# Four-layer graph neural network on sixteen graphs of 512 nodes

A Trainium2 kernel in raw Bass, and a series of changes to it. Each change is traced through the code, then its result is given.

The kernel runs sixteen graphs through an attention layer, a relational layer, a convolution and a Laplacian layer, with normalisations between them. Each compute engine runs its own `step(p, g, n)`, which works on up to three neighbouring graphs: two steps fill the pipeline, a loop of seven trips holds two steps each, and two more drain it. The sync engine loads `adj_in` and `x_in` into buffers chosen by graph parity and stores `y_out`. PSUM is divided into `early_t` and `early_a` for the newest graph and the four banks of `late_a` for the later layers. Order between engines comes from semaphores that count upwards over all graphs, with the thresholds computed by `th`, `all` and `loaded` of `Graph`.

## The inputs

The reference program's inputs, by name, type and shape:

~~~text
x: float32 [16, 512, 128]
adj: float32 [16, 512, 512]
nodemask: float32 [16, 512]
L0_gnn_W: float32 [128, 4, 32]
L0_gnn_a_src: float32 [4, 32]
L0_gnn_a_dst: float32 [4, 32]
L0_gnn_bias: float32 [128]
L1_gnn_W: float32 [7, 144, 128]
L1_gnn_W_edges: float32 [7, 16]
L1_gnn_b: float32 [512, 128]
L2_gnn_W: float32 [128, 128]
L2_gnn_b: float32 [128]
L3_gnn_gamma: float32 [128]
L3_gnn_beta: float32 [128]
L3_gnn_W_self: float32 [128, 128]
L3_gnn_W_neigh: float32 [128, 128]
~~~

## The kernel

This version passes the check below. Parts that the changes do not touch are left out, as marked.

~~~python
from contextlib import ExitStack
import concourse.bass as bass
from concourse import mybir
fp32 = mybir.dt.float32
f32r = mybir.dt.float32r
bf16 = mybir.dt.bfloat16
ALU = mybir.AluOpType
ACT = mybir.ActivationFunctionType
AX = mybir.AxisListType
GRAPHS, N, F = 16, 512, 128
P = 128
T = N // P
HEADS = 4
HF = F // HEADS
GRP = HF + 1
VAL = 2 * GRP
RELS, REL = 7, 16
ORDER = (0, 1, 3, 4, 2, 5, 6)
PARTS = 3
LN_EPS, DEG_EPS = 1e-5, 1e-8
SLOPE, SHIFT, EDGE = 0.2, 64.0, 0.5
ACT_SET = "natural_log_exp_and_others"
class Graph:
    def __init__(self, off, it=None):
        self.off, self.it, self.par = off, it, off % 2
    def number(self):
        return self.off if self.it is None else self.it * 2 + self.off
    def th(self, k, per):
        rest = per * self.off + k
        return rest if self.it is None else self.it * (2 * per) + rest
    def all(self, per):
        return self.th(per, per)
    def loaded(self):
        rest = 16 * (self.off // 2 + 1)
        return rest if self.it is None else self.it * 16 + rest
    def has(self, n):
        return self.it is not None or self.off >= n
    def before(self, n):
        return Graph(self.off - n, self.it)
def of_graph(piece):
    return lambda g: None if g is None else piece(g)
def graph_kernel(nc, x, adj, nodemask, w0, a_src, a_dst, bias0, w1, w_edges, b1, w2, b2,
                 gamma, beta, w_self, w_neigh, out):
    ctx = ExitStack()
    with ctx:
        def sb(name, shape, dt=fp32):
            return ctx.enter_context(nc.sbuf_tensor(name, shape, dt))
        def sem(name):
            return ctx.enter_context(nc.semaphore(name))
# ... lines 50 to 92 left out
        h0 = sb("h0", [P, T, F])
        h0t = sb("h0t", [P, N])
        mask = sb("mask", [P, T, N], bf16)
        nmask = sb("nmask", [P, T, N], bf16)
        hv = sb("hv", [P, T, F])
        sd = sb("sd", [P, T, 2, HEADS])
        smax_p = sb("smax_p", [P, HEADS])
        smax_t = sb("smax_t", [HEADS, 1])
        neg_s = sb("neg_s", [P, T, HEADS])
        s_rel = sb("s_rel", [P, T, HEADS])
        d_top = sb("d_top", [P, T, HEADS])
        d_low = sb("d_low", [P, T, HEADS])
        a2 = sb("a2", [P, T, HEADS])
        val = sb("val", [P, T, HEADS, VAL])
        rest = sb("rest", [P, T, HEADS, VAL])
        parts = [sb(f"part{i}", [P, T, HEADS, VAL], bf16) for i in range(PARTS)]
        pos = [sb(f"pos{i}", [P, T, N], bf16) for i in range(2)]
        low = sb("low", [P, T, 2, GRP])
        num = sb("num", [P, T, HEADS, GRP])
# ... lines 112 to 149 left out
        sp = sb("sp", [P, T, F])
        early_t = [ctx.enter_context(nc.psum_tensor(f"early_t{i}", [P, N], fp32)) for i in range(2)]
        early_a = ctx.enter_context(nc.psum_tensor("early_a", [P, 2, 512], fp32))
        late_a = [ctx.enter_context(nc.psum_tensor(f"late_a{i}", [P, 2, 512], fp32)) for i in range(2)]
        bank = [late_a[0][:, 0, :], late_a[0][:, 1, :], late_a[1][:, 0, :], late_a[1][:, 1, :]]
        gate_dve = sem("gate_dve")
        s_const = sem("s_const")
        s_adj = [sem(f"s_adj{i}") for i in range(2)]
        s_x = [sem(f"s_x{i}") for i in range(2)]
        s_store = sem("s_store")
        s_pool = sem("s_pool")
        s_setup = sem("s_setup")
        s_setup_pe = sem("s_setup_pe")
        s_rows = sem("s_rows")
        adj_ps = sem("adj_ps")
        adj_sb = sem("adj_sb")
        row_sum = sem("row_sum")
# ... lines 167 to 178 left out
        h0t_sb = sem("h0t_sb")
        proj_ps = sem("proj_ps")
        hv_ok = sem("hv_ok")
        sd_ok = sem("sd_ok")
        negs_ok = sem("negs_ok")
        smaxp_ok = sem("smaxp_ok")
        smaxp_ps = sem("smaxp_ps")
        smaxt_ok = sem("smaxt_ok")
        smax_ps = sem("smax_ps")
        rel_ok = sem("rel_ok")
        b_ok = sem("b_ok")
        val_ok = sem("val_ok")
        hi_ok = sem("hi_ok")
        rest_ok = sem("rest_ok")
        mid_ok = sem("mid_ok")
        lo_ok = sem("lo_ok")
        dbc_ps = sem("dbc_ps")
        pos_ok = sem("pos_ok")
        pos_used = sem("pos_used")
        low_ok = sem("low_ok")
        num_ok = sem("num_ok")
        mean_ps = sem("mean_ps")
        end0 = sem("end0")
# ... lines 202 to 236 left out
        CONST_LOADS = 13 + RELS
        block = ctx.enter_context(nc.Block())
        def run_steps(eng, step):
            step(None, None, Graph(0))
            step(None, Graph(0), Graph(1))
            with eng.Fori(0, (GRAPHS - 2) // 2) as it:
                for u in range(2):
                    step(Graph(u, it), Graph(1 + u, it), Graph(2 + u, it))
            step(Graph(GRAPHS - 2), Graph(GRAPHS - 1), None)
            step(Graph(GRAPHS - 1), None, None)
        @block.sync
        def _(sync):
            def load(g):
                if g.has(2):
                    sync.wait_ge(h1t_ps, g.before(2).th(3, 3))
                sync.dma_start(adj_in[g.par][:, :, :], adj[bass.ts(g.number(), 1), :, :].rearrange(
                    "g (t p) m -> p (g t) m", p=P)).then_inc(s_adj[g.par], 16)
                if g.has(2):
                    sync.wait_ge(xb_ok, g.before(2).all(1))
                if g.has(2):
                    sync.wait_ge(cen0, g.before(2).all(1))
                sync.dma_start(x_in[g.par][:, :, :], x[bass.ts(g.number(), 1), :, :].rearrange(
                    "g (t p) f -> p (g t) f", p=P)).then_inc(s_x[g.par], 16)
            def store(g):
                sync.wait_ge(y_ok, g.all(1))
                sync.dma_start(out[bass.ts(g.number(), 1), :, :].rearrange(
                    "g (t p) f -> p (g t) f", p=P), y_out[:, :, :]).then_inc(s_store, 16)
            load(Graph(0))
            load(Graph(1))
            with nc.sync.Fori(0, (GRAPHS - 2) // 2) as it:
                for u in range(2):
                    load(Graph(2 + u, it))
                    store(Graph(u, it))
            store(Graph(GRAPHS - 2))
            store(Graph(GRAPHS - 1))
            sync.wait_ge(s_store, 16 * GRAPHS)
        @block.gpsimd
        def _(pool):
            nc.gpsimd.memset(ident[:], 0.0).then_inc(s_pool, 1)
            pool.wait_ge(s_pool, 1)
            nc.gpsimd.affine_select(out=ident[:], in_=ident[:], compare_op=ALU.not_equal, fill=1.0,
                                    base=0, pattern=[[-1, P]], channel_multiplier=1).then_inc(s_pool, 1)
            nc.gpsimd.memset(half_neg[:], -0.5).then_inc(s_pool, 1)
            pool.wait_ge(s_pool, 3)
            @of_graph
            def add_bias(g):
                pool.wait_ge(s_x[g.par], g.loaded())
                if g.has(2):
                    pool.wait_ge(end0, g.before(2).all(7))
                nc.gpsimd.tensor_tensor(xb[g.par][:], x_in[g.par][:], bias0_bc[:].unsqueeze(1).broadcast_to([P, T, F]),
                                        ALU.add).then_inc(xb_ok, 1)
            @of_graph
            def rstd_0(g):
                pool.wait_ge(bn0, g.all(3))
                nc.gpsimd.tensor_tensor(rstd0[:], ve0[:], half_neg[:, 0:T], ALU.pow).then_inc(pow0, 1)
            @of_graph
            def degrees(g):
                pool.wait_ge(deg_in, g.all(3))
                nc.gpsimd.tensor_tensor(deg_pow[g.par][:].rearrange("p a t -> p (a t)"),
                                        deg[g.par][:].rearrange("p a t -> p (a t)"),
                                        half_neg[:], ALU.pow).then_inc(deg_out, 1)
            @of_graph
            def values(g):
                pool.wait_ge(b_ok, g.th(1, 2))
                pool.wait_ge(hv_ok, g.all(1))
                if g.has(1):
                    pool.wait_ge(rest_ok, g.before(1).all(1))
                for k in range(2):
                    last = nc.gpsimd.tensor_tensor(
                        val[:, :, :, k * GRP:k * GRP + HF],
                        hv[:].rearrange("p t (h f) -> p t h f", h=HEADS),
                        val[:, :, :, k * GRP + HF:k * GRP + GRP].broadcast_to([P, T, HEADS, HF]), ALU.mult)
                last.then_inc(val_ok, 1)
            def rstd(k):
                @of_graph
                def piece(g):
                    pool.wait_ge(bnl, g.th(12 if k == 3 else 3 * k, 12))
                    nc.gpsimd.tensor_tensor(rstdl[:], (ve4 if k == 3 else vel)[:], half_neg[:, 0:T], ALU.pow).then_inc(powl, 1)
                return piece
            @of_graph
            def add_b1(g):
                pool.wait_ge(end0, g.all(7))
                if g.has(1):
                    pool.wait_ge(x2_ok, g.before(1).all(1))
                nc.gpsimd.tensor_tensor(x1b[:], x1[g.par][:], b1_sb[:], ALU.add).then_inc(x1b_ok, 1)
            pool.wait_ge(s_const, 16 * CONST_LOADS)
            def step(p, g, n):
                rstd_0(n)
                add_bias(n)
                add_b1(g)
                values(n)
                rstd(2)(g)
                degrees(n)
                rstd(3)(g)
                rstd(1)(n)
            run_steps(nc.gpsimd, step)
        @block.scalar
        def _(act):
# ... lines 335 to 352 left out
            for n, r in enumerate(ORDER):
                act.dma_start(w1_sb[:, n, :], w1[r, 0:F, :]).then_inc(s_const, 16)
            act.dma_start(edge_t[:], w_edges.rearrange("r d -> d r"), allow_slow_non_contiguous=True).then_inc(s_rows, 16)
            act.wait_ge(s_setup, 5)
            cuts = ((0, 0, 2), (1, 0, 2), (0, 0, 2), (0, 2, 4), (1, 2, 4), (0, 2, 4), (0, 4, 7), (1, 4, 7))
            for row, (part, lo, hi) in enumerate(cuts):
                act.dma_start(c_rows[row:row + 1, lo * F:hi * F].bitcast(fp32),
                              c_split[0:1, part, lo * F:hi * F].bitcast(fp32)).then_inc(s_rows, 16)
            def scaled(dst, src, scale, func=ACT.Copy):
                for t in range(T):
                    last = nc.scalar.activation(dst[:, t, :], src[:, t, :], func, scale=scale[:, t:t + 1])
                return last
            @of_graph
            def adjacency(g):
                for t in range(T):
                    act.wait_ge(adj_ps, g.th(t + 1, T))
                    if t == 0:
                        if g.has(2):
                            act.wait_ge(g3_ps, g.before(2).all(1))
                        if g.has(2):
                            act.wait_ge(cols_ok, g.before(2).all(2))
                        if g.has(2):
                            act.wait_ge(deg_in, g.before(2).all(3))
                    nc.scalar.activation(adj_tr[g.par][:, t, :], early_t[t % 2][:], ACT.Copy,
                                         accum_out=sums[g.par][:, 0, t:t + 1]).then_inc(adj_sb, 1)
            @of_graph
            def row_sums(g):
                act.wait_ge(s_adj[g.par], g.loaded())
                if g.has(1):
                    act.wait_ge(row_sum, g.before(1).all(1))
                for t in range(T):
                    last = nc.scalar.activation(junk[:, t, :], adj_in[g.par][:, t, :], ACT.Copy,
                                                accum_out=sums[g.par][:, 1, t:t + 1])
                last.then_inc(row_sum, 1)
            @of_graph
            def hidden0(g):
                act.wait_ge(pow0, g.all(1))
                act.wait_ge(cen0, g.all(1))
                if g.has(1):
                    act.wait_ge(h0t_ps, g.before(1).all(1))
                scaled(h0, g0, rstd0).then_inc(h0_ok, 1)
            @of_graph
            def h0_transposed(g):
                act.wait_ge(h0t_ps, g.all(1))
                if g.has(1):
                    act.wait_ge(proj_ps, g.before(1).all(1))
                nc.scalar.copy(h0t[:], early_t[0][:]).then_inc(h0t_sb, 1)
            @of_graph
            def projected(g):
                act.wait_ge(proj_ps, g.all(1))
                if g.has(1):
                    act.wait_ge(val_ok, g.before(1).all(1))
                    act.wait_ge(mean_ps, g.before(1).all(1))
                act.wait_ge(sd_ok, g.all(1))
                nc.scalar.copy(hv[:].rearrange("p (a b) f -> p a b f", a=2),
                               early_a[:, :, 0:272].rearrange("p a (b c) -> p a b c", b=2)[:, :, :, 0:F]
                               ).then_inc(hv_ok, 1)
            @of_graph
            def no_edges(g):
                act.wait_ge(edges, g.all(1))
                if g.has(1):
                    act.wait_ge(pos_used, g.before(1).all(HEADS))
                nc.scalar.mul(nmask[:], mask[:], -1.0).then_inc(nedges, 1)
            @of_graph
            def weights(g):
                act.wait_ge(rel_ok, g.th(1, 2))
                if g.has(1):
                    act.wait_ge(rest_ok, g.before(1).all(1))
                nc.scalar.activation(val[:, :, :, HF], s_rel[:], ACT.Exp, bias=shift_c[:, 0:1])
                nc.scalar.activation(val[:, :, :, GRP + HF], s_rel[:], ACT.Exp, bias=shift_c[:, 0:1],
                                     scale=SLOPE).then_inc(b_ok, 1)
                act.wait_ge(rel_ok, g.all(2))
                if g.has(1):
                    act.wait_ge(num_ok, g.before(1).all(2))
                nc.scalar.activation(a2[:], d_low[:], ACT.Exp).then_inc(b_ok, 1)
            @of_graph
            def part_hi(g):
                act.wait_ge(val_ok, g.all(1))
                if g.has(1):
                    act.wait_ge(pos_used, g.before(1).all(HEADS))
                nc.scalar.copy(parts[0][:], val[:]).then_inc(hi_ok, 1)
            @of_graph
            def part_mid(g):
                act.wait_ge(rest_ok, g.all(1))
                nc.scalar.copy(parts[1][:], rest[:]).then_inc(mid_ok, 1)
            @of_graph
            def sums_across(g):
                act.wait_ge(sums_ps, g.all(1))
                if g.has(1):
                    act.wait_ge(hw_ps, g.before(1).all(T))
                nc.scalar.copy(sum_rows[:], bank[3][0:8, :]).then_inc(sums_sb, 1)
            @of_graph
            def hidden1(g):
                act.wait_ge(powl, g.th(1, 3))
                act.wait_ge(cenl, g.th(1, 3))
                if g.has(1):
                    act.wait_ge(h1t_ps, g.before(1).all(3))
                scaled(h1, gl, rstdl).then_inc(hl, 1)
            def operand(k, dst):
                @of_graph
                def piece(g):
                    act.wait_ge(h1t_ps, g.th(k + 1, 3))
                    nc.scalar.copy(dst[:], bank[k]).then_inc(h1t_sb, 1)
                return piece
            @of_graph
            def hidden2(g):
                act.wait_ge(powl, g.th(2, 3))
                act.wait_ge(cenl, g.th(2, 3))
                if g.has(1):
                    act.wait_ge(h2t_ps, g.before(1).all(1))
                scaled(h2, gl, rstdl).then_inc(hl, 1)
            @of_graph
            def h2_transposed(g):
                act.wait_ge(h2t_ps, g.all(1))
                nc.scalar.copy(h2t[:], bank[0]).then_inc(h2t_sb, 1)
            @of_graph
            def conv_in(g):
                act.wait_ge(lin2_ok, g.all(1))
                scaled(y2, lin2, deg_pow[g.par][:, 0, :]).then_inc(y2_ok, 1)
            @of_graph
            def conv_out(g):
                act.wait_ge(ay2_ps, g.all(1))
                nc.scalar.copy(ay2t[:], bank[2]).then_inc(ay2_sb, 1)
            @of_graph
            def conv_relu(g):
                act.wait_ge(back_ps, g.all(1))
                if g.has(1):
                    act.wait_ge(x3_ok, g.before(1).all(1))
                scaled(r2, bank[3].rearrange("p (t f) -> p t f", t=T), scales[g.par][:, 2, :],
                       ACT.Relu).then_inc(r2_ok, 1)
            @of_graph
            def laplace_in(g):
                act.wait_ge(xn_ok, g.all(1))
                scaled(z3, xn, scales[g.par][:, 1, :]).then_inc(z3_ok, 1)
            @of_graph
            def xn_transposed(g):
                act.wait_ge(xnt_ps, g.all(1))
                nc.scalar.copy(xnt[:], bank[0]).then_inc(xnt_sb, 1)
            @of_graph
            def laplace_out(g):
                act.wait_ge(g3_ps, g.all(1))
                nc.scalar.copy(g3t[:], bank[1]).then_inc(g3_sb, 1)
            @of_graph
            def laplace_scaled(g):
                act.wait_ge(p3_ps, g.all(1))
                if g.has(1):
                    act.wait_ge(pre_ok, g.before(1).all(1))
                scaled(p2, bank[3].rearrange("p (t f) -> p t f", t=T), scales[g.par][:, 0, :]
                       ).then_inc(p2_ok, 1)
            @of_graph
            def softplus(g):
                act.wait_ge(pre_ok, g.all(1))
                nc.scalar.activation(mag[:], pre[:], ACT.Abs).then_inc(soft, 1)
                act.wait_ge(soft, g.th(1, 3))
                nc.scalar.activation(ex[:], mag[:], ACT.Exp, scale=-1.0).then_inc(soft, 1)
                act.wait_ge(soft, g.th(2, 3))
                nc.scalar.activation(lg[:], ex[:], ACT.Ln, bias=1.0).then_inc(soft, 1)
            act.wait_ge(s_setup, 4)
            def step(p, g, n):
                adjacency(n)
                sums_across(g)
                operand(0, h1t)(g)
                hidden0(n)
                h0_transposed(n)
                operand(1, aht)(g)
                projected(n)
                weights(n)
                operand(2, atht)(g)
                no_edges(n)
                part_hi(n)
                part_mid(n)
                softplus(p)
                row_sums(n)
# ... lines 526 to 537 left out
        def _(dve):
            V = nc.vector
# ... lines 540 to 542 left out
            for i in range(2):
                last = V.memset(sum_cols[i][:, :, 6:8].bitcast(fp32), 1.0)
            last.then_inc(s_setup, 1)
            dve.wait_ge(s_const, 16 * CONST_LOADS)
            V.tensor_tensor(wa_tmp[:], a_bc[:], w0c[:, 0:F].unsqueeze(1).broadcast_to([P, 2, F]), ALU.mult
                            ).then_inc(s_setup, 1)
            V.tensor_tensor(w3_sum[:], w3_self[:], w3_neigh[:], ALU.add)
            dve.wait_ge(s_setup, 2)
            V.tensor_reduce(w0c[:, F:F + 2 * HEADS], wa_tmp[:].rearrange("p a (h f) -> p (a h) f", h=HEADS),
                            AX.X, ALU.add)
# ... lines 553 to 555 left out
            V.tensor_copy(c_row[:].rearrange("p r f -> p (r f)"),
                          early_a[0:1, :, :].rearrange("p a n -> p (a n)")[:, 0:RELS * F]).then_inc(s_setup, 1)
            dve.wait_ge(s_setup, 3)
            c_flat = c_row[:].rearrange("p r f -> p (r f)")
            V.tensor_copy(c_split[:, 0, :], c_flat).then_inc(s_setup, 1)
            dve.wait_ge(s_setup, 4)
            V.tensor_tensor(c_split[:, 1, :], c_flat, c_split[:, 0, :].bitcast(fp32), ALU.subtract
                            ).then_inc(s_setup, 1)
            def norm(src, g, stats, mv, ve, cen, relu, bn, per, k, cen_sig):
                for t in range(T):
# ... lines 566 to 583 left out
            def norm0(g):
                dve.wait_ge(s_x[g.par], g.loaded())
                if g.has(1):
                    dve.wait_ge(h0_ok, g.before(1).all(1))
                norm(x_in[g.par], g, st0, mv0, ve0, g0, True, bn0, 3, 0, cen0)
            @of_graph
            def edge_mask(g):
                dve.wait_ge(adj_sb, g.all(T))
                if g.has(1):
                    dve.wait_ge(nedges, g.before(1).all(1))
                if g.has(1):
                    dve.wait_ge(pos_ok, g.before(1).all(HEADS))
                V.tensor_scalar(mask[:], adj_tr[g.par][:], EDGE, None, ALU.is_gt).then_inc(edges, 1)
            @of_graph
            def degrees(g):
# ... lines 599 to 612 left out
                for a, o in ((1, 0), (0, 3)):
                    last = V.tensor_copy(cols[:, :, o:o + 2], sums[g.par][:, a, :].unsqueeze(2).broadcast_to([P, T, 2]))
                last.then_inc(cols_ok, 1)
                dve.wait_ge(cols_ok, g.th(1, 2))
                for a, o in ((1, 0), (0, 3)):
                    last = V.tensor_tensor(cols[:, :, o + 2], sums[g.par][:, a, :],
                                           cols[:, :, o].bitcast(fp32), ALU.subtract)
                last.then_inc(cols_ok, 1)
            @of_graph
            def scores(g):
                dve.wait_ge(proj_ps, g.all(1))
                if g.has(1):
                    dve.wait_ge(b_ok, g.before(1).all(2))
                if g.has(1):
                    dve.wait_ge(pos_ok, g.before(1).all(HEADS))
                if g.has(1):
                    dve.wait_ge(dbc_ps, g.before(1).all(HEADS))
                proj = early_a[:, :, 0:272].rearrange("p a (b c) -> p a b c", b=2)
                V.tensor_copy(sd[:].rearrange("p (a b) k h -> p a b (k h)", a=2), proj[:, :, :, F:F + 8]
                              ).then_inc(sd_ok, 1)
                dve.wait_ge(sd_ok, g.all(1))
                V.tensor_reduce(smax_p[:], sd[:, :, 0, :].rearrange("p t h -> p h t"), AX.X, ALU.max
                                ).then_inc(smaxp_ok, 1)
                V.tensor_scalar(neg_s[:], sd[:, :, 0, :], -1.0, None, ALU.mult).then_inc(negs_ok, 1)
            @of_graph
            def node_scales(g):
                dve.wait_ge(deg_out, g.all(1))
                sc, dp, zd = scales[g.par], deg_pow[g.par], zero_deg[g.par]
                V.tensor_tensor(sc[:, 0, :], zd[:, 0, :], dp[:, 1, :], ALU.subtract)
                V.tensor_tensor(sc[:, 1, :], dp[:, 2, :], zd[:, 1, :], ALU.subtract)
                V.tensor_tensor(sc[:, 2, :], dp[:, 0, :],
                                mask_t[:, bass.ts(g.number(), 1), :].rearrange("p g t -> p (g t)"), ALU.mult
                                ).then_inc(deg_ok, 1)
            @of_graph
            def top_score(g):
                dve.wait_ge(smaxp_ps, g.all(1))
                V.tensor_reduce(smax_t[:], early_a[0:HEADS, 0, 0:P], AX.X, ALU.max).then_inc(smaxt_ok, 1)
            @of_graph
            def weights(g):
                dve.wait_ge(smax_ps, g.all(1))
                top = early_a[:, 1, 0:HEADS].unsqueeze(1).broadcast_to([P, T, HEADS])
                V.tensor_tensor(s_rel[:], sd[:, :, 0, :], top, ALU.subtract)
                V.tensor_tensor(d_top[:], sd[:, :, 1, :], top, ALU.add).then_inc(rel_ok, 1)
                dve.wait_ge(rel_ok, g.th(1, 2))
                V.tensor_scalar(d_low[:], d_top[:], SLOPE - 1.0, 0.0, ALU.mult, ALU.min).then_inc(rel_ok, 1)
            @of_graph
            def part_rest(g):
                dve.wait_ge(hi_ok, g.all(1))
                if g.has(1):
                    dve.wait_ge(mid_ok, g.before(1).all(1))
                V.tensor_tensor(rest[:], val[:], parts[0][:], ALU.subtract).then_inc(rest_ok, 1)
            @of_graph
            def part_lo(g):
                dve.wait_ge(mid_ok, g.all(1))
                if g.has(1):
                    dve.wait_ge(pos_used, g.before(1).all(HEADS))
                V.tensor_tensor(parts[2][:], rest[:], parts[1][:], ALU.subtract).then_inc(lo_ok, 1)
            def head(h):
                @of_graph
                def piece(g):
                    dve.wait_ge(dbc_ps, g.th(h + 1, HEADS))
                    dve.wait_ge(edges, g.all(1))
                    dve.wait_ge(negs_ok, g.all(1))
                    if h >= 2:
                        dve.wait_ge(pos_used, g.th(h - 1, HEADS))
                    elif g.has(1):
                        dve.wait_ge(pos_used, g.before(1).th(h + 3, HEADS))
                    for t in range(T):
                        last = V.scalar_tensor_tensor(pos[h % 2][:, t, :], early_t[(h + 1) % 2][:],
                                                      neg_s[:, t, h:h + 1], mask[:, t, :],
                                                      ALU.is_gt, ALU.mult)
                    last.then_inc(pos_ok, 1)
                return piece
            def pair(g, q):
                dve.wait_ge(pos_used, g.th(2 * q + 2, HEADS))
                dve.wait_ge(b_ok, g.all(2))
                if q == 0:
                    if g.has(1):
# ... lines 691 to 706 left out
            def attention(g):
                pair(g, 1)
                dve.wait_ge(num_ok, g.all(2))
                V.tensor_scalar(empty[:], num[:, :, :, HF], 0.0, None, ALU.is_equal).then_inc(end0, 1)
                dve.wait_ge(end0, g.th(1, 7))
                V.tensor_tensor(den[:], num[:, :, :, HF], empty[:], ALU.add).then_inc(end0, 1)
                dve.wait_ge(mean_ps, g.all(1))
                V.tensor_tensor(xe[:].rearrange("p t (h f) -> p t h f", h=HEADS),
                                early_t[1][:, 0:F].rearrange("p (h f) -> p h f", h=HEADS).unsqueeze(1).broadcast_to(
                                    [P, T, HEADS, HF]),
                                empty[:].unsqueeze(3).broadcast_to([P, T, HEADS, HF]), ALU.mult).then_inc(end0, 1)
                dve.wait_ge(end0, g.th(2, 7))
                V.reciprocal(rden[:], den[:]).then_inc(end0, 1)
# ... lines 720 to 730 left out
            def norm1(g):
                dve.wait_ge(end0, g.all(7))
                if g.has(1):
                    dve.wait_ge(xg_ok, g.before(1).all(1))
                norm(x1[g.par], g, stl, mvl, vel, gl, True, bnl, 12, 0, cenl)
            def largest(t):
                @of_graph
                def piece(g):
                    dve.wait_ge(hw_ps, g.th(t + 1, T))
                    V.tensor_reduce(best[:, t, :], late_a[t % 2][:].rearrange("p a n -> p (a n)")[:, 0:RELS * F]
                                    .rearrange("p (r f) -> p f r", f=F), AX.X, ALU.max).then_inc(best_ok, 1)
                return piece
            @of_graph
            def residual1(g):
                dve.wait_ge(best_ok, g.all(T))
                dve.wait_ge(x1b_ok, g.all(1))
                V.tensor_tensor(x2[:], best[:], x1b[:], ALU.add).then_inc(x2_ok, 1)
            @of_graph
            def norm2(g):
                dve.wait_ge(x2_ok, g.all(1))
                dve.wait_ge(hl, g.th(1, 2))
                norm(x2, g, stl, mvl, vel, gl, True, bnl, 12, 1, cenl)
            @of_graph
            def conv(g):
                dve.wait_ge(lin2_ps, g.all(1))
                if g.has(1):
                    dve.wait_ge(y2_ok, g.before(1).all(1))
                V.tensor_tensor(lin2[:], bank[1].rearrange("p (t f) -> p t f", t=T),
                                b2_bc[:].unsqueeze(1).broadcast_to([P, T, F]), ALU.add).then_inc(lin2_ok, 1)
            @of_graph
            def residual2(g):
                dve.wait_ge(r2_ok, g.all(1))
                V.tensor_tensor(x3[:], x2[:], r2[:], ALU.add).then_inc(x3_ok, 1)
            @of_graph
            def norm3(g):
                dve.wait_ge(x3_ok, g.all(1))
                dve.wait_ge(hl, g.th(2, 2))
                norm(x3, g, stl, mvl, vel, gl, True, bnl, 12, 2, cenl)
            @of_graph
            def norm4(g):
# ... lines 771 to 779 left out
                dve.wait_ge(bnl, g.th(11, 12))
                V.scalar_tensor_tensor(ve4[:], vel[:], LN_EPS, mv4[:, :, 1], ALU.mult, ALU.add).then_inc(bnl, 1)
                for t in range(T):
                    last = V.scalar_tensor_tensor(xg[:, t, :], gl[:, t, :], mv4[:, t, 0:1], gamma_bc[:],
# ... lines 784 to 797 left out
            def laplace(g):
                dve.wait_ge(p2_ok, g.all(1))
                if g.has(1):
                    dve.wait_ge(s_store, g.before(1).all(16))
                if g.has(1):
                    dve.wait_ge(soft, g.before(1).all(3))
                V.tensor_tensor(pre[:], p2[:], bank[2].rearrange("p (t f) -> p t f", t=T), ALU.add
                                ).then_inc(pre_ok, 1)
            @of_graph
            def softplus(g):
                dve.wait_ge(soft, g.all(3))
                dve.wait_ge(pre_ok, g.all(1))
                V.scalar_tensor_tensor(sp[:], pre[:], 0.0, lg[:], ALU.max, ALU.add).then_inc(sp_ok, 1)
                dve.wait_ge(sp_ok, g.all(1))
                V.tensor_tensor(y_out[:], sp[:], x3[:], ALU.add).then_inc(y_ok, 1)
            def step(p, g, n):
                norm0(n)
                edge_mask(n)
                scores(n)
                head(0)(n)
                top_score(n)
                weights(n)
                head(1)(n)
                largest(0)(g)
                part_rest(n)
                largest(1)(g)
                part_lo(n)
# ... lines 825 to 845 left out
        def _(pe):
# ... lines 847 to 850 left out
            tr(early_t[0][:, 0:P], w2_in[:], ident[:])
            tr(early_t[0][:, P:P + GRAPHS * T], mask_in[:], ident[0:GRAPHS * T, 0:GRAPHS * T])
            for n, r in enumerate(ORDER):
                last = mm(early_a[0:1, n // 4, (n % 4) * F:(n % 4 + 1) * F], edge_t[:, r:r + 1], w1_edge[:, r, :],
                          start=True, stop=True)
            last.then_inc(s_setup_pe, 1)
            pe.wait_ge(s_setup, 3)
            @of_graph
            def adjacency(g):
                pe.wait_ge(s_adj[g.par], g.loaded())
                for t in range(T):
                    if t == 0:
                        if g.has(1):
                            pe.wait_ge(pos_ok, g.before(1).th(HEADS, HEADS))
                    elif t == 1:
                        if g.has(1):
                            pe.wait_ge(end0, g.before(1).th(3, 7))
                    else:
                        pe.wait_ge(adj_sb, g.th(t - 1, T))
                    for i in range(T):
                        last = tr(early_t[t % 2][:, i * P:(i + 1) * P], adj_in[g.par][:, i, t * P:(t + 1) * P],
                                  ident[:])
                    last.then_inc(adj_ps, 1)
            @of_graph
            def h0_transposed(g):
                pe.wait_ge(adj_sb, g.th(3, T))
                pe.wait_ge(h0_ok, g.all(1))
                for t in range(T):
                    last = tr(early_t[0][:, t * P:(t + 1) * P], h0[:, t, :], ident[:])
                last.then_inc(h0t_ps, 1)
            @of_graph
            def project(g):
                pe.wait_ge(h0t_sb, g.all(1))
                if g.has(1):
                    pe.wait_ge(num_ok, g.before(1).all(2))
                for t in range(T):
                    last = mm(early_a[:, t // 2, (t % 2) * 136:(t % 2 + 1) * 136], h0t[:, t * P:(t + 1) * P], w0c[:],
                              start=True, stop=True)
                last.then_inc(proj_ps, 1)
            def head(h):
                @of_graph
                def piece(g):
                    if h < 2:
                        spread(g, h + 2)
                    q, hh = h // 2, h % 2
                    if hh == 0:
                        pe.wait_ge(lo_ok, g.all(1))
                        if q == 0:
                            pe.wait_ge(hv_ok, g.all(1))
                            pe.wait_ge(nedges, g.all(1))
                        else:
                            pe.wait_ge(num_ok, g.th(q, 2))
                        for i in range(T):
                            for t in range(T):
                                for n in range(PARTS):
                                    o = (i % 2) * 2 * VAL
                                    mm(early_a[:, i // 2, o:o + 2 * VAL].rearrange("p (h v) -> p h v", h=2)[:, :, GRP:VAL],
                                       nmask[:, t, i * P:(i + 1) * P], parts[n][:, t, 2 * q:2 * q + 2, GRP:VAL],
                                       start=(i % 2 == 0 and t == 0 and n == 0), stop=False, skip_group_check=True)
                    pe.wait_ge(pos_ok, g.th(h + 1, HEADS))
                    for i in range(T):
                        o = ((i % 2) * 2 + hh) * VAL
                        for t in range(T):
                            for n in range(PARTS):
                                last = mm(early_a[:, i // 2, o:o + VAL], pos[h % 2][:, t, i * P:(i + 1) * P],
                                          parts[n][:, t, h, :], start=False,
                                          stop=(i % 2 == 1 and hh == 1 and t == T - 1 and n == PARTS - 1),
                                          skip_group_check=True)
                    last.then_inc(pos_used, 1)
                return piece
            @of_graph
            def spread01(g):
                pe.wait_ge(sd_ok, g.all(1))
                spread(g, 0)
                spread(g, 1)
            @of_graph
            def top_rows(g):
                pe.wait_ge(smaxp_ok, g.all(1))
                pe.wait_ge(hv_ok, g.all(1))
                tr(early_a[0:HEADS, 0, 0:P], smax_p[:], ident[:]).then_inc(smaxp_ps, 1)
            @of_graph
            def top_all(g):
                pe.wait_ge(smaxt_ok, g.all(1))
                mm(early_a[:, 1, 0:HEADS], smax_t[:, 0:1].broadcast_to([HEADS, P]), ident[0:HEADS, 0:HEADS],
                   start=True, stop=True).then_inc(smax_ps, 1)
            def spread(g, h):
                if h == 0:
                    pe.wait_ge(adj_sb, g.all(T))
                elif h == 1:
                    pe.wait_ge(h0t_sb, g.all(1))
                else:
                    pe.wait_ge(pos_ok, g.th(h - 1, HEADS))
                for i in range(T):
                    last = tr(early_t[(h + 1) % 2][:, i * P:(i + 1) * P],
                              sd[:, i, 1, h:h + 1].broadcast_to([P, P]), ident[:])
                last.then_inc(dbc_ps, 1)
            @of_graph
            def finish(g):
                pe.wait_ge(pos_ok, g.th(3, HEADS))
                for t in range(T):
                    last = mm(early_t[1][:, 0:F], mean_w[:], hv[:, t, :], start=(t == 0), stop=(t == T - 1))
                last.then_inc(mean_ps, 1)
            @of_graph
            def norm1(g):
                pe.wait_ge(cols_ok, g.all(2))
                if g.has(1):
                    pe.wait_ge(p2_ok, g.before(1).all(1))
                for t in range(T):
                    last = tr(bank[3][0:8, t * P:(t + 1) * P], sum_cols[g.par][:, t, :].bitcast(fp32), ident[:])
                last.then_inc(sums_ps, 1)
                pe.wait_ge(hl, g.th(1, 2))
                if g.has(1):
                    pe.wait_ge(xnt_sb, g.before(1).all(1))
                for t in range(T):
                    last = tr(bank[0][:, t * P:(t + 1) * P], h1[:, t, :], ident[:])
                last.then_inc(h1t_ps, 1)
                if g.has(1):
                    pe.wait_ge(pre_ok, g.before(1).all(1))
                pe.wait_ge(adj_sb, g.all(T))
                for t in range(T):
                    last = mm(bank[1], h1[:, t, :], adj_tr[g.par][:, t, :], start=(t == 0), stop=(t == T - 1))
                last.then_inc(h1t_ps, 1)
            @of_graph
            def norm1_tr(g):
                for t in range(T):
                    last = mm(bank[2], h1[:, t, :], adj_in[g.par][:, t, :], start=(t == 0), stop=(t == T - 1))
                last.then_inc(h1t_ps, 1)
            @of_graph
            def relations(g):
                pe.wait_ge(s_rows, 16 * 9)
                for t in range(T):
                    if t == 0:
                        pe.wait_ge(h1t_sb, g.th(3, 3))
                        pe.wait_ge(sums_sb, g.all(1))
                    elif t >= 2:
                        pe.wait_ge(best_ok, g.th(t - 1, T))
                    blk = slice(t * P, (t + 1) * P)
                    acc = late_a[t % 2]
                    mm(acc[:, 0, 0:2 * F], aht[:, blk], w1_sb[:, 0:2, :], start=True, stop=False, skip_group_check=True)
                    mm(acc[:, 0, 2 * F:4 * F], atht[:, blk], w1_sb[:, 2:4, :], start=False, stop=False, skip_group_check=True)
                    mm(acc[:, 0, :], sum_rows[:, blk], c_rows[:, 0:4 * F], start=False, stop=True, skip_group_check=True)
                    mm(acc[:, 1, 0:3 * F], h1t[:, blk], w1_sb[:, 4:7, :], start=True, stop=False)
                    mm(acc[:, 1, 0:3 * F], sum_rows[:, blk], c_rows[:, 4 * F:7 * F], start=False, stop=True
                       ).then_inc(hw_ps, 1)
# ... lines 995 to 1006 left out
            def conv_product(g):
                pe.wait_ge(y2_ok, g.all(1))
                for t in range(T):
                    mm(bank[2], y2[:, t, :], adj_tr[g.par][:, t, :], start=(t == 0), stop=False, skip_group_check=True)
                for t in range(T):
                    last = mm(bank[2][:, t * P:(t + 1) * P], y2[:, t, :], ident[:], start=False, stop=(t == T - 1),
                              skip_group_check=True)
                last.then_inc(ay2_ps, 1)
            @of_graph
            def back(g):
                pe.wait_ge(ay2_sb, g.all(1))
                for t in range(T):
                    last = tr(bank[3][:, t * P:(t + 1) * P], ay2t[:, t * P:(t + 1) * P], ident[:])
                last.then_inc(back_ps, 1)
# ... lines 1021 to 1041 left out
                last.then_inc(p3_ps, 1)
            def step(p, g, n):
                adjacency(n)
                norm1(g)
                h0_transposed(n)
                project(n)
                spread01(n)
                top_rows(n)
                norm1_tr(g)
                top_all(n)
                relations(g)
                head(0)(n)
                head(1)(n)
                conv(g)
                conv_product(g)
                back(g)
# ... lines 1058 to 1063 left out
_INS = ["x", "adj", "nodemask", "L0_gnn_W", "L0_gnn_a_src", "L0_gnn_a_dst", "L0_gnn_bias", "L1_gnn_W",
        "L1_gnn_W_edges", "L1_gnn_b", "L2_gnn_W", "L2_gnn_b", "L3_gnn_gamma", "L3_gnn_beta",
        "L3_gnn_W_self", "L3_gnn_W_neigh"]
_OUT = ((GRAPHS, N, F), "float32")
def kernel(**inputs):
# ... lines 1069 to 1073 left out
    for name in _INS:
        a = np.ascontiguousarray(inputs[name])
        arrays[f"in_{name}"] = a
        args.append(nc.dram_tensor(f"in_{name}", a.shape, mybir.dt.from_np(a.dtype), kind="ExternalInput").ap())
    shape, dtype = _OUT
    args.append(nc.dram_tensor("out_y", shape, mybir.dt.from_np(np.dtype(dtype)), kind="ExternalOutput").ap())
# ... lines 1080 to 1082 left out
~~~

## The check

Each version is built for the chip and then run in the instruction-level simulator with its race detector on. The run must end, and the outputs must be finite and agree with the reference within bounds. A version can fail by a data race (a PSUM bank conflict among them), a semaphore race, a deadlock, NaN or inf, wrong values, a read of memory that it has not written, or a refusal by the build. The simulator fills memory that was never written with NaN and refuses most reads of bytes that still belong to an earlier tile.

## Change 1, to the kernel above

~~~diff
--- before.py
+++ after.py
@@ -7,6 +7,7 @@
 ALU = mybir.AluOpType
 ACT = mybir.ActivationFunctionType
 AX = mybir.AxisListType
+RMAX = bass.bass_isa.ReduceOp.max
 GRAPHS, N, F = 16, 512, 128
 P = 128
 T = N // P
@@ -97,11 +98,12 @@
         hv = sb("hv", [P, T, F])
         sd = sb("sd", [P, T, 2, HEADS])
         smax_p = sb("smax_p", [P, HEADS])
-        smax_t = sb("smax_t", [HEADS, 1])
+        smax = sb("smax", [P, HEADS])
         neg_s = sb("neg_s", [P, T, HEADS])
         s_rel = sb("s_rel", [P, T, HEADS])
         d_top = sb("d_top", [P, T, HEADS])
         d_low = sb("d_low", [P, T, HEADS])
+        b12 = sb("b12", [P, T, HEADS, 2])
         a2 = sb("a2", [P, T, HEADS])
         val = sb("val", [P, T, HEADS, VAL])
         rest = sb("rest", [P, T, HEADS, VAL])
@@ -153,6 +155,7 @@
         late_a = [ctx.enter_context(nc.psum_tensor(f"late_a{i}", [P, 2, 512], fp32)) for i in range(2)]
         bank = [late_a[0][:, 0, :], late_a[0][:, 1, :], late_a[1][:, 0, :], late_a[1][:, 1, :]]
         gate_dve = sem("gate_dve")
+        gate_pool = sem("gate_pool")
         s_const = sem("s_const")
         s_adj = [sem(f"s_adj{i}") for i in range(2)]
         s_x = [sem(f"s_x{i}") for i in range(2)]
@@ -182,12 +185,11 @@
         sd_ok = sem("sd_ok")
         negs_ok = sem("negs_ok")
         smaxp_ok = sem("smaxp_ok")
-        smaxp_ps = sem("smaxp_ps")
-        smaxt_ok = sem("smaxt_ok")
-        smax_ps = sem("smax_ps")
+        smax_ok = sem("smax_ok")
         rel_ok = sem("rel_ok")
         b_ok = sem("b_ok")
         val_ok = sem("val_ok")
+        valc_ok = sem("valc_ok")
         hi_ok = sem("hi_ok")
         rest_ok = sem("rest_ok")
         mid_ok = sem("mid_ok")
@@ -297,15 +299,20 @@
                                         half_neg[:], ALU.pow).then_inc(deg_out, 1)
             @of_graph
             def values(g):
+                pool.wait_ge(smaxp_ok, g.all(1))
+                pool.sem_inc(gate_pool, 1)
+                nc.gpsimd.partition_all_reduce(smax[:], smax_p[:], P, RMAX).then_inc(smax_ok, 1)
                 pool.wait_ge(b_ok, g.th(1, 2))
                 pool.wait_ge(hv_ok, g.all(1))
                 if g.has(1):
-                    pool.wait_ge(rest_ok, g.before(1).all(1))
+                    pool.wait_ge(lo_ok, g.before(1).all(1))
+                if g.has(1):
+                    pool.wait_ge(rest_ok, g.before(1).th(1, 1))
                 for k in range(2):
                     last = nc.gpsimd.tensor_tensor(
                         val[:, :, :, k * GRP:k * GRP + HF],
                         hv[:].rearrange("p t (h f) -> p t h f", h=HEADS),
-                        val[:, :, :, k * GRP + HF:k * GRP + GRP].broadcast_to([P, T, HEADS, HF]), ALU.mult)
+                        b12[:, :, :, k:k + 1].broadcast_to([P, T, HEADS, HF]), ALU.mult)
                 last.then_inc(val_ok, 1)
             def rstd(k):
                 @of_graph
@@ -417,9 +424,9 @@
             def weights(g):
                 act.wait_ge(rel_ok, g.th(1, 2))
                 if g.has(1):
-                    act.wait_ge(rest_ok, g.before(1).all(1))
-                nc.scalar.activation(val[:, :, :, HF], s_rel[:], ACT.Exp, bias=shift_c[:, 0:1])
-                nc.scalar.activation(val[:, :, :, GRP + HF], s_rel[:], ACT.Exp, bias=shift_c[:, 0:1],
+                    act.wait_ge(valc_ok, g.before(1).all(1))
+                nc.scalar.activation(b12[:, :, :, 0], s_rel[:], ACT.Exp, bias=shift_c[:, 0:1])
+                nc.scalar.activation(b12[:, :, :, 1], s_rel[:], ACT.Exp, bias=shift_c[:, 0:1],
                                      scale=SLOPE).then_inc(b_ok, 1)
                 act.wait_ge(rel_ok, g.all(2))
                 if g.has(1):
@@ -428,6 +435,7 @@
             @of_graph
             def part_hi(g):
                 act.wait_ge(val_ok, g.all(1))
+                act.wait_ge(valc_ok, g.all(1))
                 if g.has(1):
                     act.wait_ge(pos_used, g.before(1).all(HEADS))
                 nc.scalar.copy(parts[0][:], val[:]).then_inc(hi_ok, 1)
@@ -644,17 +652,18 @@
                                 mask_t[:, bass.ts(g.number(), 1), :].rearrange("p g t -> p (g t)"), ALU.mult
                                 ).then_inc(deg_ok, 1)
             @of_graph
-            def top_score(g):
-                dve.wait_ge(smaxp_ps, g.all(1))
-                V.tensor_reduce(smax_t[:], early_a[0:HEADS, 0, 0:P], AX.X, ALU.max).then_inc(smaxt_ok, 1)
-            @of_graph
             def weights(g):
-                dve.wait_ge(smax_ps, g.all(1))
-                top = early_a[:, 1, 0:HEADS].unsqueeze(1).broadcast_to([P, T, HEADS])
+                dve.wait_ge(smax_ok, g.all(1))
+                top = smax[:].unsqueeze(1).broadcast_to([P, T, HEADS])
                 V.tensor_tensor(s_rel[:], sd[:, :, 0, :], top, ALU.subtract)
                 V.tensor_tensor(d_top[:], sd[:, :, 1, :], top, ALU.add).then_inc(rel_ok, 1)
                 dve.wait_ge(rel_ok, g.th(1, 2))
                 V.tensor_scalar(d_low[:], d_top[:], SLOPE - 1.0, 0.0, ALU.mult, ALU.min).then_inc(rel_ok, 1)
+                dve.wait_ge(b_ok, g.th(1, 2))
+                if g.has(1):
+                    dve.wait_ge(hi_ok, g.before(1).all(1))
+                V.tensor_copy(val[:, :, :, HF], b12[:, :, :, 0])
+                V.tensor_copy(val[:, :, :, GRP + HF], b12[:, :, :, 1]).then_inc(valc_ok, 1)
             @of_graph
             def part_rest(g):
                 dve.wait_ge(hi_ok, g.all(1))
@@ -815,7 +824,6 @@
                 edge_mask(n)
                 scores(n)
                 head(0)(n)
-                top_score(n)
                 weights(n)
                 head(1)(n)
                 largest(0)(g)
@@ -923,16 +931,6 @@
                 pe.wait_ge(sd_ok, g.all(1))
                 spread(g, 0)
                 spread(g, 1)
-            @of_graph
-            def top_rows(g):
-                pe.wait_ge(smaxp_ok, g.all(1))
-                pe.wait_ge(hv_ok, g.all(1))
-                tr(early_a[0:HEADS, 0, 0:P], smax_p[:], ident[:]).then_inc(smaxp_ps, 1)
-            @of_graph
-            def top_all(g):
-                pe.wait_ge(smaxt_ok, g.all(1))
-                mm(early_a[:, 1, 0:HEADS], smax_t[:, 0:1].broadcast_to([HEADS, P]), ident[0:HEADS, 0:HEADS],
-                   start=True, stop=True).then_inc(smax_ps, 1)
             def spread(g, h):
                 if h == 0:
                     pe.wait_ge(adj_sb, g.all(T))
@@ -1046,9 +1044,7 @@
                 h0_transposed(n)
                 project(n)
                 spread01(n)
-                top_rows(n)
                 norm1_tr(g)
-                top_all(n)
                 relations(g)
                 head(0)(n)
                 head(1)(n)
~~~

The cross-partition maximum moves from tensor-engine steps to partition_all_reduce into smax, and the exponentials go to b12, from which the vector engine copies them into val. Two things are to be checked: whether b12 is rewritten only after values and both copies have read it, and whether val is rewritten only after part_hi and part_rest of the previous graph have read it.

The first two Exp activations in `weights` write `b12`. The vector engine's two copies read it, and the second raises `valc_ok`; graph n's activations wait for `valc_ok` of graph n - 1. `values` also reads `b12` and raises `val_ok`. The activation queue is strict FIFO (the Trainium skill, PSUM — Partial Sum Buffer), and `projected(n)`, ahead of `weights(n)`, waits for `val_ok` of the previous graph. Both readers are therefore finished before a rewrite.

In `val`, columns 0–31 and 33–64 come from `values`, and columns 32 and 65 from the copies. `part_rest` reads `val` after `hi_ok`, so `rest_ok` of graph n - 1, awaited by `values`, covers `part_hi` too. The copies wait for `hi_ok`; on their own queue they follow `part_lo(n - 1)`, whose `mid_ok` wait needs `rest_ok`.

No circle is added: `smax_ok` needs `smaxp_ok` from `scores` and the pool pieces queued ahead of it, none of which waits for `weights(n)`, and `d_low` raises `rel_ok` before the vector engine waits for `b_ok`. `part_hi` waits for both `val_ok` and `valc_ok`.

Verdict: it passes the check.

Result: the version passed the check.

## Change 2, on top of change 1

~~~diff
--- before.py
+++ after.py
@@ -97,6 +97,8 @@
         nmask = sb("nmask", [P, T, N], bf16)
         hv = sb("hv", [P, T, F])
         sd = sb("sd", [P, T, 2, HEADS])
+        d_rows = sb("d_rows", [HEADS, N])
+        d_all = [sb(f"d_all{i}", [P, HEADS, N]) for i in range(2)]
         smax_p = sb("smax_p", [P, HEADS])
         smax = sb("smax", [P, HEADS])
         neg_s = sb("neg_s", [P, T, HEADS])
@@ -160,6 +162,7 @@
         s_adj = [sem(f"s_adj{i}") for i in range(2)]
         s_x = [sem(f"s_x{i}") for i in range(2)]
         s_store = sem("s_store")
+        s_d = [[sem(f"s_d{i}_{h}") for h in range(HEADS)] for i in range(2)]
         s_pool = sem("s_pool")
         s_setup = sem("s_setup")
         s_setup_pe = sem("s_setup_pe")
@@ -194,7 +197,8 @@
         rest_ok = sem("rest_ok")
         mid_ok = sem("mid_ok")
         lo_ok = sem("lo_ok")
-        dbc_ps = sem("dbc_ps")
+        drow_ps = sem("drow_ps")
+        drow_sb = sem("drow_sb")
         pos_ok = sem("pos_ok")
         pos_used = sem("pos_used")
         low_ok = sem("low_ok")
@@ -263,12 +267,21 @@
                 sync.wait_ge(y_ok, g.all(1))
                 sync.dma_start(out[bass.ts(g.number(), 1), :, :].rearrange(
                     "g (t p) f -> p (g t) f", p=P), y_out[:, :, :]).then_inc(s_store, 16)
+            def spread(g):
+                sync.wait_ge(drow_sb, g.all(1))
+                if g.has(2):
+                    sync.wait_ge(pos_ok, g.before(2).all(HEADS))
+                for h in range(HEADS):
+                    sync.dma_start(d_all[g.par][:, h, :], d_rows[h:h + 1, :].unsqueeze(1).broadcast_to([1, P, N])
+                                   ).then_inc(s_d[g.par][h], 16)
             load(Graph(0))
             load(Graph(1))
-            with nc.sync.Fori(0, (GRAPHS - 2) // 2) as it:
-                for u in range(2):
-                    load(Graph(2 + u, it))
-                    store(Graph(u, it))
+            for n in range(GRAPHS):
+                spread(Graph(n))
+                if 1 <= n < GRAPHS - 1:
+                    load(Graph(n + 1))
+                if n >= 2:
+                    store(Graph(n - 2))
             store(Graph(GRAPHS - 2))
             store(Graph(GRAPHS - 1))
             sync.wait_ge(s_store, 16 * GRAPHS)
@@ -415,6 +428,13 @@
                                early_a[:, :, 0:272].rearrange("p a (b c) -> p a b c", b=2)[:, :, :, 0:F]
                                ).then_inc(hv_ok, 1)
             @of_graph
+            def targets(g):
+                act.wait_ge(drow_ps, g.all(1))
+                if g.has(1):
+                    for h in range(HEADS):
+                        act.wait_ge(s_d[1 - g.par][h], g.before(1).loaded())
+                nc.scalar.copy(d_rows[:], early_t[1][0:HEADS, :]).then_inc(drow_sb, 1)
+            @of_graph
             def no_edges(g):
                 act.wait_ge(edges, g.all(1))
                 if g.has(1):
@@ -524,6 +544,7 @@
                 h0_transposed(n)
                 operand(1, aht)(g)
                 projected(n)
+                targets(n)
                 weights(n)
                 operand(2, atht)(g)
                 no_edges(n)
@@ -634,7 +655,7 @@
                 if g.has(1):
                     dve.wait_ge(pos_ok, g.before(1).all(HEADS))
                 if g.has(1):
-                    dve.wait_ge(dbc_ps, g.before(1).all(HEADS))
+                    dve.wait_ge(drow_ps, g.before(1).all(1))
                 proj = early_a[:, :, 0:272].rearrange("p a (b c) -> p a b c", b=2)
                 V.tensor_copy(sd[:].rearrange("p (a b) k h -> p a b (k h)", a=2), proj[:, :, :, F:F + 8]
                               ).then_inc(sd_ok, 1)
@@ -679,7 +700,7 @@
             def head(h):
                 @of_graph
                 def piece(g):
-                    dve.wait_ge(dbc_ps, g.th(h + 1, HEADS))
+                    dve.wait_ge(s_d[g.par][h], g.loaded())
                     dve.wait_ge(edges, g.all(1))
                     dve.wait_ge(negs_ok, g.all(1))
                     if h >= 2:
@@ -687,7 +708,7 @@
                     elif g.has(1):
                         dve.wait_ge(pos_used, g.before(1).th(h + 3, HEADS))
                     for t in range(T):
-                        last = V.scalar_tensor_tensor(pos[h % 2][:, t, :], early_t[(h + 1) % 2][:],
+                        last = V.scalar_tensor_tensor(pos[h % 2][:, t, :], d_all[g.par][:, h, :],
                                                       neg_s[:, t, h:h + 1], mask[:, t, :],
                                                       ALU.is_gt, ALU.mult)
                     last.then_inc(pos_ok, 1)
@@ -869,7 +890,7 @@
                 for t in range(T):
                     if t == 0:
                         if g.has(1):
-                            pe.wait_ge(pos_ok, g.before(1).th(HEADS, HEADS))
+                            pe.wait_ge(h0t_sb, g.before(1).all(1))
                     elif t == 1:
                         if g.has(1):
                             pe.wait_ge(end0, g.before(1).th(3, 7))
@@ -898,8 +919,6 @@
             def head(h):
                 @of_graph
                 def piece(g):
-                    if h < 2:
-                        spread(g, h + 2)
                     q, hh = h // 2, h % 2
                     if hh == 0:
                         pe.wait_ge(lo_ok, g.all(1))
@@ -927,24 +946,15 @@
                     last.then_inc(pos_used, 1)
                 return piece
             @of_graph
-            def spread01(g):
+            def targets(g):
                 pe.wait_ge(sd_ok, g.all(1))
-                spread(g, 0)
-                spread(g, 1)
-            def spread(g, h):
-                if h == 0:
-                    pe.wait_ge(adj_sb, g.all(T))
-                elif h == 1:
-                    pe.wait_ge(h0t_sb, g.all(1))
-                else:
-                    pe.wait_ge(pos_ok, g.th(h - 1, HEADS))
+                pe.wait_ge(adj_sb, g.all(T))
                 for i in range(T):
-                    last = tr(early_t[(h + 1) % 2][:, i * P:(i + 1) * P],
-                              sd[:, i, 1, h:h + 1].broadcast_to([P, P]), ident[:])
-                last.then_inc(dbc_ps, 1)
+                    last = tr(early_t[1][0:HEADS, i * P:(i + 1) * P], sd[:, i, 1, :], ident[:])
+                last.then_inc(drow_ps, 1)
             @of_graph
             def finish(g):
-                pe.wait_ge(pos_ok, g.th(3, HEADS))
+                pe.wait_ge(drow_sb, g.all(1))
                 for t in range(T):
                     last = mm(early_t[1][:, 0:F], mean_w[:], hv[:, t, :], start=(t == 0), stop=(t == T - 1))
                 last.then_inc(mean_ps, 1)
@@ -1043,7 +1053,7 @@
                 norm1(g)
                 h0_transposed(n)
                 project(n)
-                spread01(n)
+                targets(n)
                 norm1_tr(g)
                 relations(g)
                 head(0)(n)
~~~

The per-head spreading through PSUM is replaced by one transpose into early_t[1], a copy to d_rows and broadcast DMAs into d_all, and the sync queue is reordered around them. Two things are to be checked: whether d_rows and d_all are rewritten only after their last readers finish, and whether every reuse of early_t follows the last read of its previous contents.

`targets` on the activation engine writes `d_rows` after waiting, for all four heads, on `s_d[1 - g.par][h]` at `g.before(1).loaded()`. Each broadcast adds 16 to its own semaphore, and the full 16 means that all its data has landed (the Trainium skill, DMA: Bandwidth & Descriptors). So graph n - 1's reads of `d_rows` are over. `d_all[g.par]` is refilled after `pos_ok` reaches `g.before(2).all(HEADS)`, four counts per graph, one from each `head` that reads it.

`early_t[0]` holds transposes 0 and 2, then `h0`. `adj_sb` at `g.th(3, T)` frees it for `h0`, and `h0t_sb` of the previous graph frees it for the next `adjacency`. `early_t[1]` holds transposes 1 and 3, the target rows, then the mean. `adj_sb` at `g.all(T)`, `drow_sb`, and `end0` at `g.before(1).th(3, 7)`, raised by `xe`, separate these.

`head(0)` waits for `s_d`, but `scores`, which feeds `targets` through `sd_ok`, stands ahead of it. On the sync queue `spread` of graph n stands behind `load` of graph n and `store` of graph n - 3, which await only work of earlier steps. The chain therefore runs forward.

Verdict: it passes the check.

Result: the version passed the check.

## Change 3, on top of change 2

~~~diff
--- before.py
+++ after.py
@@ -275,11 +275,10 @@
                     sync.dma_start(d_all[g.par][:, h, :], d_rows[h:h + 1, :].unsqueeze(1).broadcast_to([1, P, N])
                                    ).then_inc(s_d[g.par][h], 16)
             load(Graph(0))
-            load(Graph(1))
             for n in range(GRAPHS):
+                if n + 1 < GRAPHS:
+                    load(Graph(n + 1))
                 spread(Graph(n))
-                if 1 <= n < GRAPHS - 1:
-                    load(Graph(n + 1))
                 if n >= 2:
                     store(Graph(n - 2))
             store(Graph(GRAPHS - 2))
~~~

On the sync queue, load of graph n + 1 is now issued before spread of graph n, and load(Graph(1)) moves into the loop. Two things are to be checked: whether the h1t_ps, xb_ok and cen0 waits in load can be met before spread(Graph(n)) has been issued, and whether every graph is loaded once, in order, so that s_adj and s_x match g.loaded().

At trip n the queue has already issued `spread` for graphs 0 to n - 1, and `load(Graph(n + 1))` waits for work of graph n - 1. Its `xb_ok` and `cen0` come from `add_bias(n - 1)` and `norm0(n - 1)`, which lie one step back. Its third `h1t_ps` comes from `norm1_tr`, in the tensor engine's step for graph n.

That step first issues `adjacency`, `norm1`, `h0_transposed`, `project` and `targets`. `targets` needs `sd_ok` from `scores(n)`, and on the vector engine `scores(n)` precedes `head(0)(n)`, where `s_d[g.par][h]` of graph n is first awaited. Of the broadcasts, the activation engine's `targets(n)` awaits only those of graph n - 1. So `h1t_ps` rises while `spread(Graph(n))` is still unissued.

`load(Graph(0))` stands before the loop, and trips 0 to 14 issue graphs 1 to 15, one each, in order. Each load adds 16 to the semaphores of its parity, so graphs 0 and 1 bring 16, graphs 2 and 3 bring 32, matching `16 * (self.off // 2 + 1)`. The rewrite guards inside `load` travel with it.

Verdict: it passes the check.

Result: the version passed the check.

## Change 4, to the kernel above

~~~diff
--- before.py
+++ after.py
@@ -370,7 +370,7 @@
                         if g.has(2):
                             act.wait_ge(g3_ps, g.before(2).all(1))
                         if g.has(2):
-                            act.wait_ge(cols_ok, g.before(2).all(2))
+                            act.wait_ge(cols_ok, g.before(2).all(4))
                         if g.has(2):
                             act.wait_ge(deg_in, g.before(2).all(3))
                     nc.scalar.activation(adj_tr[g.par][:, t, :], early_t[t % 2][:], ACT.Copy,
~~~

In the activation engine's adjacency, the wait on cols_ok for the graph two back uses all(4) instead of all(2). Two things are to be checked: whether cols_ok can reach that count without needing the sums that this adjacency call or a later one produces, and whether sums[g.par] is rewritten only after its readers for the graph two back have finished.

`cols_ok` rises twice per graph: once after the copies into `cols` and once after the subtractions. After graphs 0, 1 and 2 it stands at 6. The new wait for graph 2 is `all(4)` of graph 0, which is 4 and is met by graphs 0 and 1. For graph 3 it is `all(4)` of graph 1: 4 * 1 + 4 = 8, which needs graph 3's own columns.

Those columns read `sums[g.par][:, a, :]` with `a` equal to 0, which the four activations of this same `adjacency` fill through `accum_out`. The activation engine waits at `t == 0`, before the first of them, so `adj_sb` stays at 12. The vector engine's step for graph 3 opens with `norm0(n)` and `edge_mask(n)`; the latter needs `adj_sb` at 16 and parks, with graph 3's column work behind it. Each engine waits for the other.

On rewriting `sums[g.par]`, a count of 4 already covers graph 1's copies and subtractions. Asking for 8 endangers no data; it stops the pipeline at graph 3.

Verdict: it deadlocks.

Result: the version deadlocked.

~~~text
DeadlockException: Deadlock detected!
simulate(): machine quiescent with 13 timeline(s) still parked — deadlock:
  Core 0: ACT waits for DVE, DVE waits for ACT.
  The program has branches, so an instruction said to be still to come may never run.
  Core 0: ACT is stuck at I-599 (EventSemaphore, just before kernel.py:376): cols_ok (Sem119) is 6 and must be >= 8. DVE I-1297 (TensorCopy, kernel.py:614) adds 1 on each pass of its loop, and DVE is stuck in that loop at I-1493; 3 more instructions would add to it.
  Core 0: DVE is stuck at I-1493 (EventSemaphore, just before kernel.py:596): adj_sb (Sem112) is 12 and must be >= 16. ACT I-456 (Activation, kernel.py:376) adds 1 on each pass of its loop, and ACT is stuck in that loop at I-599; 7 more instructions would add to it.
[cut]
~~~

## Change 5, to the kernel above

~~~diff
--- before.py
+++ after.py
@@ -300,7 +300,9 @@
                 pool.wait_ge(b_ok, g.th(1, 2))
                 pool.wait_ge(hv_ok, g.all(1))
                 if g.has(1):
-                    pool.wait_ge(rest_ok, g.before(1).all(1))
+                    pool.wait_ge(lo_ok, g.before(1).all(1))
+                if g.has(1):
+                    pool.wait_ge(rest_ok, g.before(1).th(1, 1))
                 for k in range(2):
                     last = nc.gpsimd.tensor_tensor(
                         val[:, :, :, k * GRP:k * GRP + HF],
~~~

In values, a wait on lo_ok of the previous graph is added, and the rest_ok wait is written with th(1, 1) in place of all(1). Two things are to be checked: whether lo_ok of the previous graph can be reached without val_ok of the current one, and whether the rest_ok threshold still covers every read of val by the previous graph.

`lo_ok` of graph n - 1 is raised by `part_lo(n - 1)`, which waits for `mid_ok` of that graph. `part_mid` waits for `rest_ok`, `part_rest` for `hi_ok`, and `part_hi` for `val_ok`, all of graph n - 1. Its other wait, `pos_used`, concerns graph n - 2. So `val_ok` of graph n is not in the chain.

The count is in fact already there when `values(n)` reaches the wait. `b_ok` at `g.th(1, 2)` needs `rel_ok` from the vector engine, where `scores(n)` has passed `pos_ok` at `g.before(1).all(HEADS)`. That includes `head(2)` of graph n - 1, which waited for `pos_used` from the tensor engine's `head(0)`, and that piece passes `pe.wait_ge(lo_ok, g.all(1))` before it raises `pos_used`.

`all(per)` returns `th(per, per)`, so `th(1, 1)` and `all(1)` are both n for graph n - 1, and `rest_ok` rises once per graph. `part_rest` reads `val` after `hi_ok`, hence after `part_hi` has copied it. `part_lo` reads `rest` and `parts[1]`. The threshold covers both readers.

Verdict: it passes the check.

Result: the version passed the check.
